# A change to a kernel

A Trainium2 kernel in raw Bass. Each change is traced through the code before it is run; then its result is given, and at the end why.

## The inputs

From the reference program:

~~~python
kernel_name = 'mk_adaln_d2_jaxref_r8_0a7223'
~~~

The reference program's inputs, by name, type and shape:

~~~text
L0_attn_x: float32 [4, 512, 256]
L0_attn_Wq: float32 [256, 256]
L0_attn_Wkv: float32 [32, 256]
L0_attn_Wo: float32 [256, 256]
L0_ffn_router_weight: float32 [64, 256]
L0_ffn_router_bias: float32 [64]
L0_ffn_expert_bias: float32 [64, 256]
L0_c: float32 [4, 256]
L0_wmod: float32 [256, 1536]
L1_attn_Wq: float32 [2048, 256]
L1_attn_Wk: float32 [2048, 256]
L1_attn_Wv: float32 [2048, 256]
L1_attn_Wo: float32 [256, 2048]
L1_attn_gq: float32 [128]
L1_attn_gk: float32 [128]
L1_ffn_lut: float32 [16]
L1_ffn_gate_idx: int32 [688, 256]
L1_ffn_up_idx: int32 [688, 256]
L1_ffn_down_idx: int32 [256, 688]
L1_c: float32 [4, 256]
L1_wmod: float32 [256, 1536]
~~~

## The kernel

This version passes the check below. Parts that the changes do not touch are left out, as marked.

~~~python
from contextlib import ExitStack
import concourse.bass as bass
from concourse import mybir
F32 = mybir.dt.float32
F32R = mybir.dt.float32r
BF16 = mybir.dt.bfloat16
I32 = mybir.dt.int32
ALU = mybir.AluOpType
ACT = mybir.ActivationFunctionType
AX = mybir.AxisListType
P = 128
NB = 4
SEQ = 512
QT = SEQ // P
D = 256
KT = D // P
NH = 16
HD0 = 16
HD1 = 128
HG = 4
NG = NH // HG
ITEMS = HG * QT
NE = 64
TOPK = 8
INTER = 688
MT = -(-INTER // P)
LAST = INTER - (MT - 1) * P
LUT = 16
NMOD = 6
SA, CA, GA, SB, CB, GB = range(NMOD)
EPS = 1e-5
NEWTON = 3
NEG = -1e30
Q_SLOT = (0, 0, 0, 1, 1, 2, 2, 1)
K_SLOT = (0, 1, 2, 0, 1, 0, 1, 2)
SLOTS = len(Q_SLOT)
LAG = 2
LAG1 = 3
SCORE_BANKS = (3, 4, 2)
ORDER = (0, 3, 1, 2)
class Chain:
    def __init__(self, eng, sem):
        self.eng, self.sem, self.base, self.n = eng, sem, 0, 0
    def begin(self, base):
        self.base, self.n = base, 0
    def step(self, ins):
        self.n += 1
        ins.then_inc(self.sem, 1)
        self.eng.wait_ge(self.sem, self.base + self.n)
def rsqrt(dve, ch, y, t, v):
    ch.step(dve.tensor_scalar(t.bitcast(I32), v.bitcast(I32), 1, None, ALU.arith_shift_right))
    ch.step(dve.tensor_scalar(y.bitcast(I32), t.bitcast(I32), -1.0, float(0x5F3759DF), ALU.mult, ALU.add))
    for _ in range(NEWTON):
        ch.step(dve.tensor_tensor(t, y, y, ALU.mult))
        ch.step(dve.scalar_tensor_tensor(out=t, in0=t, scalar=-0.5, in1=v, op0=ALU.mult, op1=ALU.mult))
        ch.step(dve.scalar_tensor_tensor(out=y, in0=t, scalar=1.5, in1=y, op0=ALU.add, op1=ALU.mult))
def f32(ap):
    return ap.bitcast(F32)
def build(nc, a, out):
    x_v = a["x"].rearrange("b (t p) d -> p (b t) d", p=P)
    out_v = out.rearrange("b (t p) d -> p (b t) d", p=P)
    q_parts = nc.dram_tensor("q_parts", (3, D, NB * SEQ), BF16).ap()
    h1_saved = nc.dram_tensor("h1_saved", (NB, P, 2 * KT * SEQ), F32).ap()
    wffn_saved = nc.dram_tensor("wffn_saved", (P, 2 * KT * INTER + MT * D), F32).ap()
    with ExitStack() as top:
        sems = {}
        def sem(name):
            if name not in sems:
                sems[name] = top.enter_context(nc.semaphore(name))
            return sems[name]
        def sb(stack, name, shape, dt=F32):
            return stack.enter_context(nc.sbuf_tensor(name, shape, dt))
        bank = [top.enter_context(nc.psum_tensor(f"bank{i}", [P, 512], F32)) for i in range(8)]
        x = sb(top, "x", [P, NB * QT, D])
        mod1 = sb(top, "mod1", [P, NB, NMOD, D])
        identf = sb(top, "identf", [P, P])
        identb = sb(top, "identb", [P, P], BF16)
        maskb = sb(top, "maskb", [P, P], BF16)
        pad = sb(top, "pad", [P, 32])
        hN = sb(top, "hN", [P, QT, D])
        hH = sb(top, "hH", [P, KT, SEQ], F32R)
        hL = sb(top, "hL", [P, KT, SEQ], F32R)
        stats = sb(top, "stats", [P, QT, 6])
        mv = sb(top, "mv", [P, QT, 2])
        sm = sb(top, "sm", [P, 4, 2 * ITEMS])
        negmax = sb(top, "negmax", [P, ITEMS])
        sums = sb(top, "sums", [P, ITEMS])
        rsum = sb(top, "rsum", [P, ITEMS])
        probs = sb(top, "probs", [P, 4, SEQ])
        ytmp = sb(top, "ytmp", [P, 2, D])
# ... lines 91 to 99 left out
        w0H = sb(s0, "w0H", [P, KT, W0N], F32R)
        w0L = sb(s0, "w0L", [P, KT, W0N], F32R)
        WQ, WK, WV, WO, WR = (slice(o, o + n) for o, n in
                              ((0, D), (D, P), (D + P, HD0), (D + P + HD0, D), (2 * D + P + HD0, NE)))
        ebias = sb(s0, "ebias", [NE, D])
        rbias = sb(s0, "rbias", [P, NE])
# ... lines 106 to 110 left out
        kst = sb(s0, "kst", [P, NB * SEQ], BF16)
        v0 = sb(s0, "v0", [P, NB * QT, HD0])
        qst = sb(s0, "qst", [P, NH * SEQ], BF16)
        pT0 = sb(s0, "pT0", [P, 2, SEQ])
        oTok = sb(s0, "oTok", [P, QT, D])
        oH0 = sb(s0, "oH0", [P, KT, SEQ], F32R)
        oL0 = sb(s0, "oL0", [P, KT, SEQ], F32R)
        lg = sb(s0, "lg", [P, QT, NE])
        ex = sb(s0, "ex", [P, QT, NE])
        rest = sb(s0, "rest", [P, QT, NE])
        top8 = sb(s0, "top8", [P, QT, TOPK])
        rsm = sb(s0, "rsm", [P, 4, QT])
        wT = sb(s0, "wT", [NE, SEQ])
# ... lines 124 to 157 left out
        def xb(b, t, n=1):
            return x[:, bass.ds(b * QT + t, n), :]
        def modb(l, b, c):
            return mod[l][:, bass.ds(b, 1), c, :]
        def mm3(pe, o, wH, wL, mH, mL, start, stop):
            pe.matmul(o, wL, mH, start=start, stop=False)
            pe.matmul(o, wH, mL, start=False, stop=False)
            return pe.matmul(o, wH, mH, start=False, stop=stop)
        class Norm:
# ... lines 167 to 169 left out
            def dve(self, dve, ch, b, r):
                vector_carrier(dve)
                for t in range(QT):
                    last = dve.bn_stats(stats[:, t, :], xb(b, t))
                ch.step(last)
                vector_carrier(dve)
                for t in range(QT):
                    last = dve.bn_aggr(mv[:, t, :], stats[:, t, :])
                ch.step(last)
                ch.step(dve.tensor_scalar(sm[:, 0, 0:QT], mv[:, :, 1], EPS, None, ALU.add))
                rsqrt(dve, ch, sm[:, 2, 0:QT], sm[:, 1, 0:QT], sm[:, 0, 0:QT])
                for t in range(QT):
                    last = dve.tensor_scalar(hN[:, t, :], xb(b, t), mv[:, t, 0:1], sm[:, 2, t:t + 1],
                                             ALU.subtract, ALU.mult)
                ch.step(last)
                m, s = modb(self.layer, b, self.c), modb(self.layer, b, self.s)
                ch.step(dve.tensor_tensor(hN[:, :, :], hN[:, :, :], m.to_broadcast([P, QT, D]), ALU.mult))
                dve.tensor_tensor(hN[:, :, :], hN[:, :, :], s.to_broadcast([P, QT, D]),
                                  ALU.add).then_inc(self.h, 1)
                for k in range(KT):
                    dve.wait_ge(self.hi, r * KT + k + 1)
                    dve.tensor_tensor(hL[:, k, :], bank[6 + k][:, :], f32(hH[:, k, :]),
                                      ALU.subtract).then_inc(self.lo, 1)
            def act(self, act, r, free):
                free()
                for k in range(KT):
                    act.wait_ge(self.tp, r * KT + k + 1)
                    act.activation(hH[:, k, :], bank[6 + k][:, :], ACT.Copy).then_inc(self.hi, 1)
            def pe(self, pe, r):
                pe.wait_ge(self.h, r + 1)
                for k in range(KT):
                    for t in range(QT):
                        last = pe.transpose(bank[6 + k][:, t * P:(t + 1) * P], hN[:, t, k * P:(k + 1) * P],
                                            identf[:, :])
                    last.then_inc(self.tp, 1)
            def wait_ready(self, pe, r):
                pe.wait_ge(self.lo, (r + 1) * KT)
        norm_a0 = Norm("norm_a0", 0, CA, SA)
        norm_f0 = Norm("norm_f0", 0, CB, SB)
        norm_a1 = Norm("norm_a1", 1, CA, SA)
# ... lines 210 to 219 left out
        q_loaded = sem("q_loaded")
        s0_pe, max0, exp0, t0_pe, ev0, pv0, oev0 = map(
            sem, ("scores0", "max0", "exp0", "turned0", "pT0_ready", "pv0", "o0_ready"))
        ot_pe, ot_hi, ot_lo, y0_pe, x0_add = map(sem, ("oT_pe", "oT_hi", "oT_lo", "y0_pe", "x0_added"))
        r_pe, r_nmax, r_exp, r_w, r_tp, r_wT, r_y, r_done = map(
            sem, ("route_pe", "route_max", "route_exp", "route_w", "route_tp", "route_wT", "route_y", "route_done"))
        h1_stored = sem("h1_stored")
# ... lines 227 to 235 left out
        y1_gated, rsum1 = sem("y1_gated"), sem("rsum1")
# ... lines 237 to 240 left out
        def vector_carrier(dve):
            dve.memset(pad[:, carriers[0]:carriers[0] + 1], 0.0)
            carriers[0] += 1
        def tensor_carrier(pe, o):
            pe.matmul(o, identb[:, :], identb[:, :], start=True, stop=True)
        block = top.enter_context(nc.Block())
        @block.sync
        def _(sp):
# ... lines 249 to 258 left out
            with sp.Fori(0, NB) as b:
                for m in range(KT):
                    sp.wait_ge(q_split, (b * KT + m + 1) * 3)
                    for i, part in enumerate((qhi, qmi, qlo)):
                        sp.dma_start(q_parts[i, m * P:(m + 1) * P, bass.ds(b * SEQ, SEQ)],
                                     part[:, m, :]).then_inc(q_stored, 16)
            sp.wait_ge(k_read, NB)
            sp.wait_ge(q_stored, NB * KT * 3 * 16)
            with sp.Fori(0, NB) as b:
                sp.wait_ge(s0_pe, b * NH * QT)
                for s, part in enumerate(Q_SLOT):
                    sp.dma_start(qst[s * HD0:(s + 1) * HD0, :].rearrange("d (h t) -> d h t", h=NH),
                                 q_parts[part].rearrange("(h d) t -> d h t", d=HD0)[:, :, bass.ds(b * SEQ, SEQ)]
                                 ).then_inc(q_loaded, 16)
                sp.wait_ge(norm_a1.lo, (b + 1) * KT)
                sp.dma_start(h1_saved[b, :, 0:KT * SEQ], f32(hH[:, :, :]).rearrange("p k t -> p (k t)")).then_inc(h1_stored, 16)
                sp.dma_start(h1_saved[b, :, KT * SEQ:], f32(hL[:, :, :]).rearrange("p k t -> p (k t)")).then_inc(h1_stored, 16)
            sp.wait_ge(h1_stored, NB * 32)
            sp.wait_ge(gat_dma, 4 * 16)
            sp.dma_start(gqk[:, 0:2], a["gqk"]).then_inc(gqk_ready, 16)
# ... lines 279 to 338 left out
        def _(act):
# ... lines 340 to 343 left out
            with act.Fori(0, NB) as b:
# ... lines 345 to 350 left out
                act.activation(v0[:, bass.ds(b * QT, QT), :], bank[3][:, 0:QT * HD0].rearrange("p (t d) -> p t d", d=HD0),
                               ACT.Copy).then_inc(v_read, 1)
            with act.Fori(0, NB) as b:
                with act.Fori(0, NG) as g:
                    it = b * NG + g
                    for i in range(ITEMS):
                        n = (i % QT + 1) * P
                        act.wait_ge(max0, it * ITEMS + i + 1)
                        act.wait_ge(t0_pe, it * ITEMS + max(i - 2, 0))
                        act.activation(probs[:, i % 3, 0:n], bank[i % 3][:, 0:n], ACT.Exp,
                                       bias=negmax[:, i:i + 1], accum_out=sums[:, i:i + 1]).then_inc(exp0, 1)
                for k in range(KT):
                    act.wait_ge(ot_pe, b * KT + k + 1)
                    act.wait_ge(y0_pe, b * 2)
                    act.activation(oH0[:, k, :], bank[k][:, :], ACT.Copy).then_inc(ot_hi, 1)
                norm_f0.act(act, b, lambda: act.wait_ge(h1_stored, b * 32))
                act.wait_ge(r_nmax, b + 1)
                for t in range(QT):
                    act.activation(ex[:, t, :], lg[:, t, :], ACT.Exp, bias=rsm[:, 0, t:t + 1],
                                   accum_out=rsm[:, 1, t:t + 1]).then_inc(r_exp, 1)
                act.wait_ge(r_tp, b + 1)
                act.activation(wT[:, :], bank[5][0:NE, :], ACT.Copy).then_inc(r_wT, 1)
                norm_a1.act(act, b, lambda: act.wait_ge(r_pe, b + 1))
            act.wait_ge(h1_stored, NB * 32)
            act.wait_ge(gqk_ready, 16)
            act.activation(gqk[:, 2:3], gqk[:, 0:1], ACT.Copy, scale=gqk[:, 1:2]).then_inc(gqk_ready, 1)
            act.wait_ge(gqk_ready, 17)
            act.activation(gqk[:, 2:3], gqk[:, 2:3], ACT.Copy, scale=HD1 ** -0.5).then_inc(gqk_ready, 1)
# ... lines 379 to 439 left out
        def _(dve):
# ... lines 441 to 473 left out
            with dve.Fori(0, NB) as b:
# ... lines 475 to 495 left out
                dve.scalar_tensor_tensor(out=kst[:, bass.ds(b * SEQ, SEQ)], in0=hb, scalar=kmask[:, 0:1], in1=lo,
                                         op0=ALU.mult, op1=ALU.add).then_inc(k_read, 1)
            assert ch.n == NA_STEPS, ch.n
            ch = chains[2]
            with dve.Fori(0, NB) as b:
                with dve.Fori(0, NG) as g:
                    it = b * NG + g
                    for s in range(ITEMS + LAG):
                        if s < ITEMS:
                            i, n = s, (s % QT + 1) * P
                            dve.wait_ge(s0_pe, it * ITEMS + i + 1)
                            dve.tensor_reduce(negmax[:, i:i + 1], bank[i % 3][:, 0:n], AX.X, ALU.max,
                                              negate=True).then_inc(max0, 1)
                        i = s - LAG
                        if i >= 0:
                            n = (i % QT + 1) * P
                            dve.wait_ge(t0_pe, it * ITEMS + i + 1)
                            dve.wait_ge(pv0, it * ITEMS + max(i - 1, 0))
                            dve.tensor_copy(pT0[:, i % 2, 0:n], bank[3 + i % 2][:, 0:n]).then_inc(ev0, 1)
                    dve.wait_ge(exp0, (it + 1) * ITEMS)
                    dve.reciprocal(rsum[:, :], sums[:, :]).then_inc(oev0, 1)
                    dve.wait_ge(oev0, it * 2 + 1)
                    dve.wait_ge(pv0, (it + 1) * ITEMS)
                    dve.wait_ge(ot_pe, b * KT)
                    dve.tensor_tensor(
                        oTok[:, :, bass.ds(g * HG * HD0, HG * HD0)].rearrange("p t (h d) -> p h t d", d=HD0),
                        bank[5][:, 0:ITEMS * HD0].rearrange("p (h t d) -> p h t d", h=HG, d=HD0),
                        rsum[:, :].rearrange("p (h t one) -> p h t one", h=HG, one=1).to_broadcast([P, HG, QT, HD0]),
                        ALU.mult).then_inc(oev0, 1)
                ch.begin(b * NB0_STEPS)
                for k in range(KT):
                    dve.wait_ge(ot_hi, b * KT + k + 1)
                    dve.tensor_tensor(oL0[:, k, :], bank[k][:, :], f32(oH0[:, k, :]), ALU.subtract).then_inc(ot_lo, 1)
                for t2 in range(2):
                    dve.wait_ge(y0_pe, b * 2 + t2 + 1)
                    ch.step(dve.tensor_tensor(ytmp[:, :, :], bank[2 + t2][:, :].rearrange("p (t d) -> p t d", d=D),
                                              modb(0, b, GA).to_broadcast([P, 2, D]), ALU.mult))
                    ch.step(dve.tensor_tensor(xb(b, 2 * t2, 2), xb(b, 2 * t2, 2), ytmp[:, :, :], ALU.add))
                norm_f0.dve(dve, ch, b, b)
                dve.wait_ge(r_pe, b + 1)
                ch.step(dve.tensor_tensor(lg[:, :, :], bank[4][:, 0:QT * NE].rearrange("p (t e) -> p t e", e=NE),
                                          rbias[:, :].rearrange("p (one e) -> p one e", one=1).to_broadcast([P, QT, NE]), ALU.add))
                dve.tensor_reduce(rsm[:, 0, :], lg[:, :, :], AX.X, ALU.max, negate=True).then_inc(r_nmax, 1)
                dve.wait_ge(r_exp, (b + 1) * QT)
                vector_carrier(dve)
                for t in range(QT):
                    last = dve.max(top8[:, t, :], ex[:, t, :])
                ch.step(last)
                vector_carrier(dve)
                for t in range(QT):
                    last = dve.match_replace(rest[:, t, :], top8[:, t, :], ex[:, t, :], 0.0)
                ch.step(last)
                ch.step(dve.tensor_tensor(ex[:, :, :], ex[:, :, :], rest[:, :, :], ALU.subtract))
                ch.step(dve.reciprocal(rsm[:, 2, :], rsm[:, 1, :]))
                ch.step(dve.tensor_reduce(rsm[:, 3, :], ex[:, :, :], AX.X, ALU.add))
                ch.step(dve.tensor_tensor(rsm[:, 3, :], rsm[:, 3, :], rsm[:, 2, :], ALU.mult))
                dve.tensor_tensor(ex[:, :, :], ex[:, :, :], rsm[:, 2, :].rearrange("p (t one) -> p t one", one=1).to_broadcast([P, QT, NE]),
                                  ALU.mult).then_inc(r_w, 1)
                dve.wait_ge(r_y, b + 1)
                for t in range(QT):
                    y = bank[t // 2][:, (t % 2) * D:(t % 2 + 1) * D]
                    ch.step(dve.scalar_tensor_tensor(out=hN[:, t, :], in0=hN[:, t, :], scalar=rsm[:, 3, t:t + 1], in1=y,
                                                     op0=ALU.mult, op1=ALU.add))
                ch.step(dve.tensor_tensor(hN[:, :, :], hN[:, :, :], modb(0, b, GB).to_broadcast([P, QT, D]), ALU.mult))
                dve.tensor_tensor(xb(b, 0, QT), xb(b, 0, QT), hN[:, :, :], ALU.add).then_inc(r_done, 1)
                dve.wait_ge(r_done, b + 1)
                norm_a1.dve(dve, ch, b, b)
            assert ch.n == NB0_STEPS, ch.n
            ch = chains[3]
            def add_y1(it, b):
                for t2 in range(2):
                    dve.wait_ge(y1_pe, it * 2 + t2 + 1)
                    dve.tensor_tensor(ytmp[:, :, :], bank[5 + t2][:, :].rearrange("p (t d) -> p t d", d=D),
                                      modb(1, b, GA).to_broadcast([P, 2, D]), ALU.mult).then_inc(y1_gated, 1)
                    dve.wait_ge(y1_gated, it * 2 + t2 + 1)
                    dve.tensor_tensor(xb(b, 2 * t2, 2), xb(b, 2 * t2, 2), ytmp[:, :, :], ALU.add).then_inc(x1_add, 1)
                    dve.wait_ge(x1_add, it * 2 + t2 + 1)
# ... lines 573 to 658 left out
        def _(pe):
# ... lines 660 to 696 left out
            with pe.Fori(0, NB) as b:
                with pe.Fori(0, NG) as g:
                    it = b * NG + g
                    pe.wait_ge(q_loaded, (b + 1) * SLOTS * 16)
                    pe.wait_ge(r_done, b)
                    for s in range(ITEMS + 3):
                        if s < ITEMS:
                            i, h, t = s, s // QT, s % QT
                            n = (t + 1) * P
                            pe.wait_ge(exp0, it * ITEMS + max(i - 2, 0))
                            pe.matmul(bank[i % 3][:, 0:n], qst[:, bass.ds((g * HG + h) * SEQ + t * P, P)],
                                      kst[:, bass.ds(b * SEQ, n)], start=True, stop=False)
                            pe.matmul(bank[i % 3][:, t * P:n], identb[:, :], maskb[:, :], start=False,
                                      stop=True).then_inc(s0_pe, 1)
                        i = s - LAG
                        if 0 <= i < ITEMS:
                            t = i % QT
                            pe.wait_ge(exp0, it * ITEMS + i + 1)
                            pe.wait_ge(ev0, it * ITEMS + max(i - 1, 0))
                            for k in range(t + 1):
                                last = pe.transpose(bank[3 + i % 2][:, k * P:(k + 1) * P],
                                                    probs[:, i % 3, k * P:(k + 1) * P], identf[:, :])
                            last.then_inc(t0_pe, 1)
                        i = s - LAG - 1
                        if i >= 0:
                            t = i % QT
                            pe.wait_ge(ev0, it * ITEMS + i + 1)
                            if i == 0:
                                pe.wait_ge(oev0, it * 2)
                            for k in range(t + 1):
                                last = pe.matmul(bank[5][:, i * HD0:(i + 1) * HD0], pT0[:, i % 2, k * P:(k + 1) * P],
                                                 v0[:, bass.ds(b * QT + k, 1), :], start=(k == 0), stop=(k == t))
                            last.then_inc(pv0, 1)
                pe.wait_ge(oev0, (b + 1) * NG * 2)
                for k in range(KT):
                    for t in range(QT):
                        last = pe.transpose(bank[k][:, t * P:(t + 1) * P], oTok[:, t, k * P:(k + 1) * P], identf[:, :])
                    last.then_inc(ot_pe, 1)
                pe.wait_ge(ot_lo, (b + 1) * KT)
                for t in range(QT):
                    rows = slice(t * P, (t + 1) * P)
                    for k in range(KT):
                        last = mm3(pe, bank[2 + t // 2][:, (t % 2) * D:(t % 2 + 1) * D], oH0[:, k, rows], oL0[:, k, rows],
                                   w0H[:, k, WO], w0L[:, k, WO], k == 0, k == KT - 1)
                    if t % 2:
                        last.then_inc(y0_pe, 1)
                norm_f0.pe(pe, b)
                norm_f0.wait_ready(pe, b)
                for t in range(QT):
                    rows = slice(t * P, (t + 1) * P)
                    for k in range(KT):
                        last = mm3(pe, bank[4][:, t * NE:(t + 1) * NE], hH[:, k, rows], hL[:, k, rows],
                                   w0H[:, k, WR], w0L[:, k, WR], k == 0, k == KT - 1)
                last.then_inc(r_pe, 1)
                pe.wait_ge(r_w, b + 1)
                tensor_carrier(pe, bank[5][:, 0:P])
                for t in range(QT):
                    last = pe.transpose(bank[5][0:NE, t * P:(t + 1) * P], ex[:, t, :], identf[:, :])
                last.then_inc(r_tp, 1)
                pe.wait_ge(r_wT, b + 1)
                for t in range(QT):
                    last = pe.matmul(bank[t // 2][:, (t % 2) * D:(t % 2 + 1) * D], wT[:, t * P:(t + 1) * P], ebias[:, :],
                                     start=True, stop=True)
                last.then_inc(r_y, 1)
                norm_a1.pe(pe, b)
                norm_a1.wait_ready(pe, b)
            def out_proj1(it):
                pe.wait_ge(o1_lo, (it + 1) * HG)
                for t in range(QT):
# ... lines 766 to 853 left out
RSQRT_STEPS = 2 + 3 * NEWTON
NORM_STEPS = 2 + 1 + RSQRT_STEPS + 1 + 1
NA_STEPS = NORM_STEPS + KT + 6
NB0_STEPS = 4 + NORM_STEPS + 1 + 2 + 4 + QT + 1 + NORM_STEPS
N1_STEPS = 5 + 1 + RSQRT_STEPS
N2_STEPS = NORM_STEPS + 2
def kernel(**inputs):
# ... lines 861 to 865 left out
    for s, part in enumerate(K_SLOT):
# ... lines 867 to 869 left out
    arrays = {
# ... lines 871 to 875 left out
        "wk0": np.tile(wk.T, (1, SLOTS)),
# ... lines 877 to 892 left out
    aps = {k: nc.dram_tensor(f"in_{k}", v.shape, mybir.dt.from_np(v.dtype), kind="ExternalInput").ap()
           for k, v in arrays.items()}
    out = nc.dram_tensor("out", (NB, SEQ, D), F32, kind="ExternalOutput").ap()
# ... lines 896 to 899 left out
~~~

## The check

Each version is built for the chip and then run in the instruction-level simulator with its race detector on. The run must end, and the outputs must be finite and agree with the reference within bounds. A version can fail by a data race, a semaphore race, a deadlock, NaN or inf, wrong values, a read of memory that it has not written, or a refusal by the build. The simulator fills memory that was never written with NaN and refuses most reads of bytes that still belong to an earlier tile. The race detector takes semaphore waits and drains, with what follows from them, as order. Queue order serves between TensorE's matmuls and transposes, except in the row-tile case below; on another engine it does not order a compute instruction's write after an earlier compute instruction's read, whatever the distance. It also counts as data races, when nothing orders them, two engines on one PSUM bank and 32-partition quadrant, reads included; two matmuls from different row tiles of one tiling mode into one bank and quadrant; and two Pool instructions in which different Q7 cores both read or both write the same 16 partitions, the cores being counted from each operand's start partition. A wait on an engine's compute instruction covers its earlier compute instructions. Most reads of SBUF or PSUM bytes last written under another tensor's name are refused, padding included.

## Change 1, to the kernel above

~~~diff
--- before.py
+++ after.py
@@ -20,6 +20,7 @@
 HG = 4
 NG = NH // HG
 ITEMS = HG * QT
+ITEMS0 = NH * QT
 NE = 64
 TOPK = 8
 INTER = 688
@@ -28,6 +29,7 @@
 LUT = 16
 NMOD = 6
 SA, CA, GA, SB, CB, GB = range(NMOD)
+NORM_PARTS = 6
 EPS = 1e-5
 NEWTON = 3
 NEG = -1e30
@@ -83,9 +85,9 @@
         stats = sb(top, "stats", [P, QT, 6])
         mv = sb(top, "mv", [P, QT, 2])
         sm = sb(top, "sm", [P, 4, 2 * ITEMS])
-        negmax = sb(top, "negmax", [P, ITEMS])
-        sums = sb(top, "sums", [P, ITEMS])
-        rsum = sb(top, "rsum", [P, ITEMS])
+        negmax = sb(top, "negmax", [P, ITEMS0])
+        sums = sb(top, "sums", [P, ITEMS0])
+        rsum = sb(top, "rsum", [P, ITEMS0])
         probs = sb(top, "probs", [P, 4, SEQ])
         ytmp = sb(top, "ytmp", [P, 2, D])
         s0 = ExitStack()
@@ -168,28 +170,37 @@
                 self.layer, self.c, self.s = layer, c, s
                 self.h, self.tp, self.hi, self.lo = (sem(f"{name}_{w}") for w in ("h", "tp", "hi", "lo"))
             def dve(self, dve, ch, b, r):
-                vector_carrier(dve)
-                for t in range(QT):
-                    last = dve.bn_stats(stats[:, t, :], xb(b, t))
-                ch.step(last)
-                vector_carrier(dve)
-                for t in range(QT):
-                    last = dve.bn_aggr(mv[:, t, :], stats[:, t, :])
-                ch.step(last)
-                ch.step(dve.tensor_scalar(sm[:, 0, 0:QT], mv[:, :, 1], EPS, None, ALU.add))
-                rsqrt(dve, ch, sm[:, 2, 0:QT], sm[:, 1, 0:QT], sm[:, 0, 0:QT])
-                for t in range(QT):
-                    last = dve.tensor_scalar(hN[:, t, :], xb(b, t), mv[:, t, 0:1], sm[:, 2, t:t + 1],
-                                             ALU.subtract, ALU.mult)
-                ch.step(last)
+                for part in range(NORM_PARTS):
+                    self.dve_part(part, dve, ch, b, r)
+            def dve_part(self, part, dve, ch, b, r):
                 m, s = modb(self.layer, b, self.c), modb(self.layer, b, self.s)
-                ch.step(dve.tensor_tensor(hN[:, :, :], hN[:, :, :], m.to_broadcast([P, QT, D]), ALU.mult))
-                dve.tensor_tensor(hN[:, :, :], hN[:, :, :], s.to_broadcast([P, QT, D]),
-                                  ALU.add).then_inc(self.h, 1)
-                for k in range(KT):
-                    dve.wait_ge(self.hi, r * KT + k + 1)
-                    dve.tensor_tensor(hL[:, k, :], bank[6 + k][:, :], f32(hH[:, k, :]),
-                                      ALU.subtract).then_inc(self.lo, 1)
+                if part == 0:
+                    vector_carrier(dve)
+                    for t in range(QT):
+                        last = dve.bn_stats(stats[:, t, :], xb(b, t))
+                    ch.step(last)
+                elif part == 1:
+                    vector_carrier(dve)
+                    for t in range(QT):
+                        last = dve.bn_aggr(mv[:, t, :], stats[:, t, :])
+                    ch.step(last)
+                    ch.step(dve.tensor_scalar(sm[:, 0, 0:QT], mv[:, :, 1], EPS, None, ALU.add))
+                    rsqrt(dve, ch, sm[:, 2, 0:QT], sm[:, 1, 0:QT], sm[:, 0, 0:QT])
+                elif part == 2:
+                    for t in range(QT):
+                        last = dve.tensor_scalar(hN[:, t, :], xb(b, t), mv[:, t, 0:1], sm[:, 2, t:t + 1],
+                                                 ALU.subtract, ALU.mult)
+                    ch.step(last)
+                elif part == 3:
+                    ch.step(dve.tensor_tensor(hN[:, :, :], hN[:, :, :], m.to_broadcast([P, QT, D]), ALU.mult))
+                elif part == 4:
+                    dve.tensor_tensor(hN[:, :, :], hN[:, :, :], s.to_broadcast([P, QT, D]),
+                                      ALU.add).then_inc(self.h, 1)
+                else:
+                    for k in range(KT):
+                        dve.wait_ge(self.hi, r * KT + k + 1)
+                        dve.tensor_tensor(hL[:, k, :], bank[6 + k][:, :], f32(hH[:, k, :]),
+                                          ALU.subtract).then_inc(self.lo, 1)
             def act(self, act, r, free):
                 free()
                 for k in range(KT):
@@ -233,6 +244,7 @@
         s1_pe, max1, exp1, nrm1, t1_pe, ev1, pv1, o1_hi, o1_lo, y1_pe, x1_add = map(
             sem, ("scores1", "max1", "exp1", "normed1", "turned1", "pT1_ready", "pv1", "o1_hi", "o1_lo",
                   "y1_pe", "x1_added"))
+        rsum0 = sem("rsum0")
         y1_gated, rsum1 = sem("y1_gated"), sem("rsum1")
         f_loaded, f_zero, f_hi, f_lo = map(sem, ("f_loaded", "f_zero", "f_hi", "f_lo"))
         gu_pe, f_silu, f_h, f_hhi, f_hlo, y2_pe, x2_add, stored = map(
@@ -264,15 +276,17 @@
                                      part[:, m, :]).then_inc(q_stored, 16)
             sp.wait_ge(k_read, NB)
             sp.wait_ge(q_stored, NB * KT * 3 * 16)
-            with sp.Fori(0, NB) as b:
-                sp.wait_ge(s0_pe, b * NH * QT)
+            def load_q(b, g):
                 for s, part in enumerate(Q_SLOT):
-                    sp.dma_start(qst[s * HD0:(s + 1) * HD0, :].rearrange("d (h t) -> d h t", h=NH),
-                                 q_parts[part].rearrange("(h d) t -> d h t", d=HD0)[:, :, bass.ds(b * SEQ, SEQ)]
+                    sp.dma_start(qst[s * HD0:(s + 1) * HD0, g * HG * SEQ:(g + 1) * HG * SEQ].rearrange("d (h t) -> d h t", h=HG),
+                                 q_parts[part].rearrange("(h d) t -> d h t", d=HD0)[:, g * HG:(g + 1) * HG, bass.ds(b * SEQ, SEQ)]
                                  ).then_inc(q_loaded, 16)
-                sp.wait_ge(norm_a1.lo, (b + 1) * KT)
-                sp.dma_start(h1_saved[b, :, 0:KT * SEQ], f32(hH[:, :, :]).rearrange("p k t -> p (k t)")).then_inc(h1_stored, 16)
-                sp.dma_start(h1_saved[b, :, KT * SEQ:], f32(hL[:, :, :]).rearrange("p k t -> p (k t)")).then_inc(h1_stored, 16)
+            for g in range(NG):
+                load_q(0, g)
+            with sp.Fori(1, NB) as b:
+                for g in range(NG):
+                    sp.wait_ge(s0_pe, (b - 1) * ITEMS0 + (g + 1) * ITEMS)
+                    load_q(b, g)
             sp.wait_ge(h1_stored, NB * 32)
             sp.wait_ge(gat_dma, 4 * 16)
             sp.dma_start(gqk[:, 0:2], a["gqk"]).then_inc(gqk_ready, 16)
@@ -350,27 +364,42 @@
                 act.wait_ge(qkv_pe, (b + 1) * (KT + 2))
                 act.activation(v0[:, bass.ds(b * QT, QT), :], bank[3][:, 0:QT * HD0].rearrange("p (t d) -> p t d", d=HD0),
                                ACT.Copy).then_inc(v_read, 1)
-            with act.Fori(0, NB) as b:
-                with act.Fori(0, NG) as g:
-                    it = b * NG + g
-                    for i in range(ITEMS):
-                        n = (i % QT + 1) * P
-                        act.wait_ge(max0, it * ITEMS + i + 1)
-                        act.wait_ge(t0_pe, it * ITEMS + max(i - 2, 0))
-                        act.activation(probs[:, i % 3, 0:n], bank[i % 3][:, 0:n], ACT.Exp,
-                                       bias=negmax[:, i:i + 1], accum_out=sums[:, i:i + 1]).then_inc(exp0, 1)
-                for k in range(KT):
+            def after0(n, b):
+                if n in (3, 4):
+                    k = n - 3
                     act.wait_ge(ot_pe, b * KT + k + 1)
                     act.wait_ge(y0_pe, b * 2)
-                    act.activation(oH0[:, k, :], bank[k][:, :], ACT.Copy).then_inc(ot_hi, 1)
-                norm_f0.act(act, b, lambda: act.wait_ge(h1_stored, b * 32))
-                act.wait_ge(r_nmax, b + 1)
-                for t in range(QT):
-                    act.activation(ex[:, t, :], lg[:, t, :], ACT.Exp, bias=rsm[:, 0, t:t + 1],
-                                   accum_out=rsm[:, 1, t:t + 1]).then_inc(r_exp, 1)
-                act.wait_ge(r_tp, b + 1)
-                act.activation(wT[:, :], bank[5][0:NE, :], ACT.Copy).then_inc(r_wT, 1)
-                norm_a1.act(act, b, lambda: act.wait_ge(r_pe, b + 1))
+                    act.activation(oH0[:, k, :], bank[6 + k][:, :], ACT.Copy).then_inc(ot_hi, 1)
+                elif n == 20:
+                    norm_f0.act(act, b, lambda: act.wait_ge(h1_stored, b * 32))
+                elif n == 28:
+                    act.wait_ge(r_nmax, b + 1)
+                    for t in range(QT):
+                        act.activation(ex[:, t, :], lg[:, t, :], ACT.Exp, bias=rsm[:, 0, t:t + 1],
+                                       accum_out=rsm[:, 1, t:t + 1]).then_inc(r_exp, 1)
+                elif n == 37:
+                    act.wait_ge(r_tp, b + 1)
+                    act.activation(wT[:, :], bank[7][0:NE, :], ACT.Copy).then_inc(r_wT, 1)
+                elif n == 54:
+                    norm_a1.act(act, b, lambda: act.wait_ge(r_pe, b + 1))
+                elif n == 58:
+                    act.wait_ge(norm_a1.lo, (b + 1) * KT)
+                    act.dma_start(h1_saved[b, :, 0:KT * SEQ], f32(hH[:, :, :]).rearrange("p k t -> p (k t)")).then_inc(h1_stored, 16)
+                    act.dma_start(h1_saved[b, :, KT * SEQ:], f32(hL[:, :, :]).rearrange("p k t -> p (k t)")).then_inc(h1_stored, 16)
+            def attend0(b, after):
+                for i in range(ITEMS0):
+                    n = (i % QT + 1) * P
+                    act.wait_ge(max0, b * ITEMS0 + i + 1)
+                    act.wait_ge(t0_pe, b * ITEMS0 + max(i - 3, 0))
+                    act.activation(probs[:, i % 4, 0:n], bank[i % 3][:, 0:n], ACT.Exp,
+                                   bias=negmax[:, i:i + 1], accum_out=sums[:, i:i + 1]).then_inc(exp0, 1)
+                    if after is not None:
+                        after0(i, after)
+            attend0(0, None)
+            with act.Fori(1, NB) as b:
+                attend0(b, b - 1)
+            for n in range(ITEMS0):
+                after0(n, NB - 1)
             act.wait_ge(h1_stored, NB * 32)
             act.wait_ge(gqk_ready, 16)
             act.activation(gqk[:, 2:3], gqk[:, 0:1], ACT.Copy, scale=gqk[:, 1:2]).then_inc(gqk_ready, 1)
@@ -497,70 +526,98 @@
                                          op0=ALU.mult, op1=ALU.add).then_inc(k_read, 1)
             assert ch.n == NA_STEPS, ch.n
             ch = chains[2]
-            with dve.Fori(0, NB) as b:
-                with dve.Fori(0, NG) as g:
-                    it = b * NG + g
-                    for s in range(ITEMS + LAG):
-                        if s < ITEMS:
-                            i, n = s, (s % QT + 1) * P
-                            dve.wait_ge(s0_pe, it * ITEMS + i + 1)
-                            dve.tensor_reduce(negmax[:, i:i + 1], bank[i % 3][:, 0:n], AX.X, ALU.max,
-                                              negate=True).then_inc(max0, 1)
-                        i = s - LAG
-                        if i >= 0:
-                            n = (i % QT + 1) * P
-                            dve.wait_ge(t0_pe, it * ITEMS + i + 1)
-                            dve.wait_ge(pv0, it * ITEMS + max(i - 1, 0))
-                            dve.tensor_copy(pT0[:, i % 2, 0:n], bank[3 + i % 2][:, 0:n]).then_inc(ev0, 1)
-                    dve.wait_ge(exp0, (it + 1) * ITEMS)
-                    dve.reciprocal(rsum[:, :], sums[:, :]).then_inc(oev0, 1)
-                    dve.wait_ge(oev0, it * 2 + 1)
-                    dve.wait_ge(pv0, (it + 1) * ITEMS)
-                    dve.wait_ge(ot_pe, b * KT)
-                    dve.tensor_tensor(
-                        oTok[:, :, bass.ds(g * HG * HD0, HG * HD0)].rearrange("p t (h d) -> p h t d", d=HD0),
-                        bank[5][:, 0:ITEMS * HD0].rearrange("p (h t d) -> p h t d", h=HG, d=HD0),
-                        rsum[:, :].rearrange("p (h t one) -> p h t one", h=HG, one=1).to_broadcast([P, HG, QT, HD0]),
-                        ALU.mult).then_inc(oev0, 1)
-                ch.begin(b * NB0_STEPS)
-                for k in range(KT):
+            def after0(n, b):
+                if n == 0:
+                    ch.begin(b * NB0_STEPS)
+                elif n in (4, 5):
+                    k = n - 4
                     dve.wait_ge(ot_hi, b * KT + k + 1)
-                    dve.tensor_tensor(oL0[:, k, :], bank[k][:, :], f32(oH0[:, k, :]), ALU.subtract).then_inc(ot_lo, 1)
-                for t2 in range(2):
+                    dve.tensor_tensor(oL0[:, k, :], bank[6 + k][:, :], f32(oH0[:, k, :]), ALU.subtract).then_inc(ot_lo, 1)
+                elif n in (9, 10):
+                    t2 = n - 9
                     dve.wait_ge(y0_pe, b * 2 + t2 + 1)
-                    ch.step(dve.tensor_tensor(ytmp[:, :, :], bank[2 + t2][:, :].rearrange("p (t d) -> p t d", d=D),
+                    ch.step(dve.tensor_tensor(ytmp[:, :, :], bank[6 + t2][:, :].rearrange("p (t d) -> p t d", d=D),
                                               modb(0, b, GA).to_broadcast([P, 2, D]), ALU.mult))
                     ch.step(dve.tensor_tensor(xb(b, 2 * t2, 2), xb(b, 2 * t2, 2), ytmp[:, :, :], ALU.add))
-                norm_f0.dve(dve, ch, b, b)
-                dve.wait_ge(r_pe, b + 1)
-                ch.step(dve.tensor_tensor(lg[:, :, :], bank[4][:, 0:QT * NE].rearrange("p (t e) -> p t e", e=NE),
-                                          rbias[:, :].rearrange("p (one e) -> p one e", one=1).to_broadcast([P, QT, NE]), ALU.add))
-                dve.tensor_reduce(rsm[:, 0, :], lg[:, :, :], AX.X, ALU.max, negate=True).then_inc(r_nmax, 1)
-                dve.wait_ge(r_exp, (b + 1) * QT)
-                vector_carrier(dve)
-                for t in range(QT):
-                    last = dve.max(top8[:, t, :], ex[:, t, :])
-                ch.step(last)
-                vector_carrier(dve)
-                for t in range(QT):
-                    last = dve.match_replace(rest[:, t, :], top8[:, t, :], ex[:, t, :], 0.0)
-                ch.step(last)
-                ch.step(dve.tensor_tensor(ex[:, :, :], ex[:, :, :], rest[:, :, :], ALU.subtract))
-                ch.step(dve.reciprocal(rsm[:, 2, :], rsm[:, 1, :]))
-                ch.step(dve.tensor_reduce(rsm[:, 3, :], ex[:, :, :], AX.X, ALU.add))
-                ch.step(dve.tensor_tensor(rsm[:, 3, :], rsm[:, 3, :], rsm[:, 2, :], ALU.mult))
-                dve.tensor_tensor(ex[:, :, :], ex[:, :, :], rsm[:, 2, :].rearrange("p (t one) -> p t one", one=1).to_broadcast([P, QT, NE]),
-                                  ALU.mult).then_inc(r_w, 1)
-                dve.wait_ge(r_y, b + 1)
-                for t in range(QT):
-                    y = bank[t // 2][:, (t % 2) * D:(t % 2 + 1) * D]
-                    ch.step(dve.scalar_tensor_tensor(out=hN[:, t, :], in0=hN[:, t, :], scalar=rsm[:, 3, t:t + 1], in1=y,
-                                                     op0=ALU.mult, op1=ALU.add))
-                ch.step(dve.tensor_tensor(hN[:, :, :], hN[:, :, :], modb(0, b, GB).to_broadcast([P, QT, D]), ALU.mult))
-                dve.tensor_tensor(xb(b, 0, QT), xb(b, 0, QT), hN[:, :, :], ALU.add).then_inc(r_done, 1)
-                dve.wait_ge(r_done, b + 1)
-                norm_a1.dve(dve, ch, b, b)
-            assert ch.n == NB0_STEPS, ch.n
+                elif 11 <= n < 11 + NORM_PARTS - 1:
+                    norm_f0.dve_part(n - 11, dve, ch, b, b)
+                elif n == 21:
+                    norm_f0.dve_part(NORM_PARTS - 1, dve, ch, b, b)
+                elif n == 26:
+                    dve.wait_ge(r_pe, b + 1)
+                    ch.step(dve.tensor_tensor(lg[:, :, :], bank[6][:, 0:QT * NE].rearrange("p (t e) -> p t e", e=NE),
+                                              rbias[:, :].rearrange("p (one e) -> p one e", one=1).to_broadcast([P, QT, NE]), ALU.add))
+                    dve.tensor_reduce(rsm[:, 0, :], lg[:, :, :], AX.X, ALU.max, negate=True).then_inc(r_nmax, 1)
+                elif n == 30:
+                    dve.wait_ge(r_exp, (b + 1) * QT)
+                    vector_carrier(dve)
+                    for t in range(QT):
+                        last = dve.max(top8[:, t, :], ex[:, t, :])
+                    ch.step(last)
+                elif n == 31:
+                    vector_carrier(dve)
+                    for t in range(QT):
+                        last = dve.match_replace(rest[:, t, :], top8[:, t, :], ex[:, t, :], 0.0)
+                    ch.step(last)
+                elif n == 32:
+                    ch.step(dve.tensor_tensor(ex[:, :, :], ex[:, :, :], rest[:, :, :], ALU.subtract))
+                    ch.step(dve.reciprocal(rsm[:, 2, :], rsm[:, 1, :]))
+                elif n == 33:
+                    ch.step(dve.tensor_reduce(rsm[:, 3, :], ex[:, :, :], AX.X, ALU.add))
+                    ch.step(dve.tensor_tensor(rsm[:, 3, :], rsm[:, 3, :], rsm[:, 2, :], ALU.mult))
+                    dve.tensor_tensor(ex[:, :, :], ex[:, :, :], rsm[:, 2, :].rearrange("p (t one) -> p t one", one=1).to_broadcast([P, QT, NE]),
+                                      ALU.mult).then_inc(r_w, 1)
+                elif n == 40:
+                    dve.wait_ge(r_y, b + 1)
+                    for t in range(QT):
+                        y = bank[6 + t // 2][:, (t % 2) * D:(t % 2 + 1) * D]
+                        last = dve.scalar_tensor_tensor(out=hN[:, t, :], in0=hN[:, t, :], scalar=rsm[:, 3, t:t + 1], in1=y,
+                                                        op0=ALU.mult, op1=ALU.add)
+                    ch.step(last)
+                elif n == 41:
+                    ch.step(dve.tensor_tensor(hN[:, :, :], hN[:, :, :], modb(0, b, GB).to_broadcast([P, QT, D]), ALU.mult))
+                elif n == 42:
+                    ch.step(dve.tensor_tensor(xb(b, 0, QT), xb(b, 0, QT), hN[:, :, :], ALU.add))
+                elif 44 <= n < 44 + NORM_PARTS - 1:
+                    norm_a1.dve_part(n - 44, dve, ch, b, b)
+                elif n == 55:
+                    norm_a1.dve_part(NORM_PARTS - 1, dve, ch, b, b)
+                    assert ch.n == NB0_STEPS, ch.n
+            def attend0(b, after):
+                for s in range(ITEMS0 + LAG + 2):
+                    if s < ITEMS0:
+                        i, n = s, (s % QT + 1) * P
+                        dve.wait_ge(s0_pe, b * ITEMS0 + i + 1)
+                        dve.tensor_reduce(negmax[:, i:i + 1], bank[i % 3][:, 0:n], AX.X, ALU.max,
+                                          negate=True).then_inc(max0, 1)
+                    i = s - LAG
+                    if 0 <= i < ITEMS0:
+                        n = (i % QT + 1) * P
+                        dve.wait_ge(t0_pe, b * ITEMS0 + i + 1)
+                        dve.wait_ge(pv0, b * ITEMS0 + max(i - 1, 0))
+                        dve.tensor_copy(pT0[:, i % 2, 0:n], bank[3 + i % 2][:, 0:n]).then_inc(ev0, 1)
+                        if i % ITEMS == ITEMS - 1:
+                            of = slice(i + 1 - ITEMS, i + 1)
+                            dve.reciprocal(rsum[:, of], sums[:, of]).then_inc(rsum0, 1)
+                    i = s - LAG - 2
+                    if i >= 0 and i % ITEMS == ITEMS - 1:
+                        g, of = i // ITEMS, slice(i + 1 - ITEMS, i + 1)
+                        dve.wait_ge(rsum0, b * NG + g + 1)
+                        dve.wait_ge(pv0, b * ITEMS0 + i + 1)
+                        if g == 0:
+                            dve.wait_ge(ot_pe, b * KT)
+                        dve.tensor_tensor(
+                            oTok[:, :, g * HG * HD0:(g + 1) * HG * HD0].rearrange("p t (h d) -> p h t d", d=HD0),
+                            bank[5][:, 0:ITEMS * HD0].rearrange("p (h t d) -> p h t d", h=HG, d=HD0),
+                            rsum[:, of].rearrange("p (h t one) -> p h t one", h=HG, one=1).to_broadcast([P, HG, QT, HD0]),
+                            ALU.mult).then_inc(oev0, 1)
+                    if after is not None and s < ITEMS0:
+                        after0(s, after)
+            attend0(0, None)
+            with dve.Fori(1, NB) as b:
+                attend0(b, b - 1)
+            for n in range(ITEMS0):
+                after0(n, NB - 1)
             ch = chains[3]
             def add_y1(it, b):
                 for t2 in range(2):
@@ -694,72 +751,85 @@
                 last.then_inc(qkv_pe, 1)
             pe.wait_ge(k_read, NB)
             pe.wait_ge(v_read, NB)
-            with pe.Fori(0, NB) as b:
-                with pe.Fori(0, NG) as g:
-                    it = b * NG + g
-                    pe.wait_ge(q_loaded, (b + 1) * SLOTS * 16)
-                    pe.wait_ge(r_done, b)
-                    for s in range(ITEMS + 3):
-                        if s < ITEMS:
-                            i, h, t = s, s // QT, s % QT
-                            n = (t + 1) * P
-                            pe.wait_ge(exp0, it * ITEMS + max(i - 2, 0))
-                            pe.matmul(bank[i % 3][:, 0:n], qst[:, bass.ds((g * HG + h) * SEQ + t * P, P)],
-                                      kst[:, bass.ds(b * SEQ, n)], start=True, stop=False)
-                            pe.matmul(bank[i % 3][:, t * P:n], identb[:, :], maskb[:, :], start=False,
-                                      stop=True).then_inc(s0_pe, 1)
-                        i = s - LAG
-                        if 0 <= i < ITEMS:
-                            t = i % QT
-                            pe.wait_ge(exp0, it * ITEMS + i + 1)
-                            pe.wait_ge(ev0, it * ITEMS + max(i - 1, 0))
-                            for k in range(t + 1):
-                                last = pe.transpose(bank[3 + i % 2][:, k * P:(k + 1) * P],
-                                                    probs[:, i % 3, k * P:(k + 1) * P], identf[:, :])
-                            last.then_inc(t0_pe, 1)
-                        i = s - LAG - 1
-                        if i >= 0:
-                            t = i % QT
-                            pe.wait_ge(ev0, it * ITEMS + i + 1)
-                            if i == 0:
-                                pe.wait_ge(oev0, it * 2)
-                            for k in range(t + 1):
-                                last = pe.matmul(bank[5][:, i * HD0:(i + 1) * HD0], pT0[:, i % 2, k * P:(k + 1) * P],
-                                                 v0[:, bass.ds(b * QT + k, 1), :], start=(k == 0), stop=(k == t))
-                            last.then_inc(pv0, 1)
-                pe.wait_ge(oev0, (b + 1) * NG * 2)
-                for k in range(KT):
-                    for t in range(QT):
-                        last = pe.transpose(bank[k][:, t * P:(t + 1) * P], oTok[:, t, k * P:(k + 1) * P], identf[:, :])
-                    last.then_inc(ot_pe, 1)
-                pe.wait_ge(ot_lo, (b + 1) * KT)
-                for t in range(QT):
-                    rows = slice(t * P, (t + 1) * P)
+            def after0(n, b):
+                if n == 1:
+                    pe.wait_ge(oev0, (b + 1) * NG)
                     for k in range(KT):
-                        last = mm3(pe, bank[2 + t // 2][:, (t % 2) * D:(t % 2 + 1) * D], oH0[:, k, rows], oL0[:, k, rows],
-                                   w0H[:, k, WO], w0L[:, k, WO], k == 0, k == KT - 1)
-                    if t % 2:
-                        last.then_inc(y0_pe, 1)
-                norm_f0.pe(pe, b)
-                norm_f0.wait_ready(pe, b)
-                for t in range(QT):
-                    rows = slice(t * P, (t + 1) * P)
-                    for k in range(KT):
-                        last = mm3(pe, bank[4][:, t * NE:(t + 1) * NE], hH[:, k, rows], hL[:, k, rows],
-                                   w0H[:, k, WR], w0L[:, k, WR], k == 0, k == KT - 1)
-                last.then_inc(r_pe, 1)
-                pe.wait_ge(r_w, b + 1)
-                tensor_carrier(pe, bank[5][:, 0:P])
-                for t in range(QT):
-                    last = pe.transpose(bank[5][0:NE, t * P:(t + 1) * P], ex[:, t, :], identf[:, :])
-                last.then_inc(r_tp, 1)
-                pe.wait_ge(r_wT, b + 1)
-                for t in range(QT):
-                    last = pe.matmul(bank[t // 2][:, (t % 2) * D:(t % 2 + 1) * D], wT[:, t * P:(t + 1) * P], ebias[:, :],
-                                     start=True, stop=True)
-                last.then_inc(r_y, 1)
-                norm_a1.pe(pe, b)
-                norm_a1.wait_ready(pe, b)
+                        for t in range(QT):
+                            last = pe.transpose(bank[6 + k][:, t * P:(t + 1) * P], oTok[:, t, k * P:(k + 1) * P], identf[:, :])
+                        last.then_inc(ot_pe, 1)
+                elif n == 7:
+                    pe.wait_ge(ot_lo, (b + 1) * KT)
+                    for t in range(QT):
+                        rows = slice(t * P, (t + 1) * P)
+                        for k in range(KT):
+                            last = mm3(pe, bank[6 + t // 2][:, (t % 2) * D:(t % 2 + 1) * D], oH0[:, k, rows], oL0[:, k, rows],
+                                       w0H[:, k, WO], w0L[:, k, WO], k == 0, k == KT - 1)
+                        if t % 2:
+                            last.then_inc(y0_pe, 1)
+                elif n == 18:
+                    norm_f0.pe(pe, b)
+                elif n == 24:
+                    norm_f0.wait_ready(pe, b)
+                    for t in range(QT):
+                        rows = slice(t * P, (t + 1) * P)
+                        for k in range(KT):
+                            last = mm3(pe, bank[6][:, t * NE:(t + 1) * NE], hH[:, k, rows], hL[:, k, rows],
+                                       w0H[:, k, WR], w0L[:, k, WR], k == 0, k == KT - 1)
+                    last.then_inc(r_pe, 1)
+                elif n == 35:
+                    pe.wait_ge(r_w, b + 1)
+                    tensor_carrier(pe, bank[7][:, 0:P])
+                    for t in range(QT):
+                        last = pe.transpose(bank[7][0:NE, t * P:(t + 1) * P], ex[:, t, :], identf[:, :])
+                    last.then_inc(r_tp, 1)
+                elif n == 38:
+                    pe.wait_ge(r_wT, b + 1)
+                    for t in range(QT):
+                        last = pe.matmul(bank[6 + t // 2][:, (t % 2) * D:(t % 2 + 1) * D], wT[:, t * P:(t + 1) * P], ebias[:, :],
+                                         start=True, stop=True)
+                    last.then_inc(r_y, 1)
+                elif n == 52:
+                    norm_a1.pe(pe, b)
+            def attend0(b, after):
+                for s in range(ITEMS0 + LAG + 1):
+                    if s < ITEMS0:
+                        i, h, t = s, s // QT, s % QT
+                        n = (t + 1) * P
+                        if i % ITEMS == 0:
+                            pe.wait_ge(q_loaded, (b * NG + i // ITEMS + 1) * SLOTS * 16)
+                        pe.wait_ge(exp0, b * ITEMS0 + max(i - 2, 0))
+                        pe.matmul(bank[i % 3][:, 0:n], qst[:, h * SEQ + t * P:h * SEQ + n],
+                                  kst[:, bass.ds(b * SEQ, n)], start=True, stop=False)
+                        pe.matmul(bank[i % 3][:, t * P:n], identb[:, :], maskb[:, :], start=False,
+                                  stop=True).then_inc(s0_pe, 1)
+                    i = s - LAG
+                    if 0 <= i < ITEMS0:
+                        t = i % QT
+                        pe.wait_ge(exp0, b * ITEMS0 + i + 1)
+                        pe.wait_ge(ev0, b * ITEMS0 + max(i - 1, 0))
+                        for k in range(t + 1):
+                            last = pe.transpose(bank[3 + i % 2][:, k * P:(k + 1) * P],
+                                                probs[:, i % 4, k * P:(k + 1) * P], identf[:, :])
+                        last.then_inc(t0_pe, 1)
+                    i = s - LAG - 1
+                    if i >= 0:
+                        t = i % QT
+                        pe.wait_ge(ev0, b * ITEMS0 + i + 1)
+                        if i % ITEMS == 0:
+                            pe.wait_ge(oev0, b * NG + i // ITEMS)
+                        c = i % ITEMS * HD0
+                        for k in range(t + 1):
+                            last = pe.matmul(bank[5][:, c:c + HD0], pT0[:, i % 2, k * P:(k + 1) * P],
+                                             v0[:, bass.ds(b * QT + k, 1), :], start=(k == 0), stop=(k == t))
+                        last.then_inc(pv0, 1)
+                    if after is not None and s < ITEMS0:
+                        after0(s, after)
+            attend0(0, None)
+            with pe.Fori(1, NB) as b:
+                attend0(b, b - 1)
+            for n in range(ITEMS0):
+                after0(n, NB - 1)
             def out_proj1(it):
                 pe.wait_ge(o1_lo, (it + 1) * HG)
                 for t in range(QT):
@@ -854,7 +924,7 @@
 RSQRT_STEPS = 2 + 3 * NEWTON
 NORM_STEPS = 2 + 1 + RSQRT_STEPS + 1 + 1
 NA_STEPS = NORM_STEPS + KT + 6
-NB0_STEPS = 4 + NORM_STEPS + 1 + 2 + 4 + QT + 1 + NORM_STEPS
+NB0_STEPS = 4 + NORM_STEPS + 1 + 2 + 4 + 3 + NORM_STEPS
 N1_STEPS = 5 + 1 + RSQRT_STEPS
 N2_STEPS = NORM_STEPS + 2
 def kernel(**inputs):
~~~

### Trace

1. Hunks in order.
- Constants: `ITEMS0` = 64, `NORM_PARTS` = 6.
- `negmax`, `sums`, `rsum` grow from 16 to 64 columns.
- `Norm.dve` is cut into six `dve_part` pieces.
- A semaphore `rsum0` is added.
- SP: the q load is cut into four column groups of `qst`, counted on `q_loaded`; the `h1_saved` stores leave SP.
- ACT, DVE, PE: `attend0(b, after)` runs 64 items with `after0(n, b-1)` interleaved. The tail moves to banks 6 and 7, `probs` uses four slots, and ACT issues the stores.
- `NB0_STEPS`: `QT + 1` becomes 3.

2. Space: three buffers gain 48 fp32 columns each, 576 bytes per partition. The total is not printed, and the growth is small.

3. Step count. n=9,10 give 4. Norm parts 0 to 3 give 1 + 13 + 1 + 1 = 16, with `RSQRT_STEPS` = 11. n=26 gives 1, n=30,31 give 2, n=32,33 give 4, n=40 to 42 give 3, norm_a1 gives 16. The sum 46 equals the new `NB0_STEPS`. `ch.begin` runs at n=0 in both traced copies, so the assert at n=55 holds.

4. `vector_carrier` advances `carriers[0]` per traced call. The tail is now traced twice, so its calls rise from 6 to 12 against the 32 columns of `pad`. The start value and the stage-1 calls are left out, so nothing is concluded.

5. Score banks 0 to 2. PE item i waits `exp0 >= b*64 + max(i-2,0)`: item 3 needs items 0..0 done, which frees bank 0. Items 0 to 2 of the next batch wait for all 64. Item 63 used bank 0, and item 0 takes bank 0 only after `exp0` 64. Sound.

6. `probs[:, i % 4]`: ACT waits `t0_pe >= i-3`, so item 4 has item 0 transposed. Banks 3 and 4: PE waits `ev0 >= i-1`, so item 2 has item 0 copied. `pT0`: DVE waits `pv0 >= i-1`, so item 2 has item 0 consumed. All three close.

7. `sums`: is the removed `exp0` wait missed by the reciprocal at i=15? DVE has waited `t0_pe >= 16`, and PE's sixteenth transpose waited `exp0 >= 16`. Ordered. `rsum` rewritten next batch after a read on the same engine: before it, DVE waits `pv0 >= b*64+14`, and PE's item 0 waited `oev0 >= b*NG`, so the old reads are done.

8. Bank 5: PE item 16 waits `oev0 >= b*NG + 1`. DVE emits that `oTok` write at s=19, and PE reaches pv item 16 at s=19 after score 19 and transpose 17, which are what DVE needs. No cycle. The last `oTok` is at s=67, inside the 68 trips.

9. Banks 6 and 7 across batches. Is the removed `norm_a1.wait_ready` needed? PE's n=1 for the next batch waits `oev0 >= (b+1)*NG`; that final `oTok` follows DVE's n=55 subtraction of the preceding tail. It covers the reads. Within a tail: transposes, `ot_hi`, `ot_lo`, y0 at n=7, DVE reads at 9 and 10, `h` at 15, PE at 18, `lo` at 21, router at 24 on bank 6, `r_w` before bank 7 at 35, `r_wT` before n=38, DVE reads at 40, then `h` before n=52. Every reuse has a wait.

10. Deadlock by slots: PE 1, ACT 3/4, DVE 4/5, PE 7, DVE 9/10, DVE 15, PE 18, ACT 20, DVE 21, PE 24, DVE 26, ACT 28, DVE 30, DVE 33, PE 35, ACT 37, PE 38, DVE 40, DVE 48, PE 52, ACT 54, DVE 55, ACT 58. Equal slots occur once: DVE n=4 waits on ACT n=3, and DVE n=5 on ACT n=4, where ACT's exp(4) needs only DVE's reduce(4), issued before n=5. No cycle.

11. `hH` and `hL`: ACT n=20 waits `h1_stored >= b*32`. Two DMAs of 16 per batch make 32, and only those issued so far can be pending, so this count is exact. The stores wait `norm_a1.lo >= (b+1)*KT`, which covers both buffers.

12. q loads. Batch 0 on SP is `for g in range(NG): load_q(0, g)` with no wait between groups. Each group is 8 DMAs, each `.then_inc(q_loaded, 16)`, so 32 DMAs and 512 counts may be in flight at once.

13. PE before item 0 waits `q_loaded >= (0*NG + 0 + 1) * SLOTS * 16` = 128. Which increments can meet it? Group 0 gives 128, but groups 1 to 3 add up to 384 to the same semaphore concurrently. Is completion ordered by the SP queue? The Trainium skill's DMA page says that completion is not FIFO per issuing engine, that a DMA's engines finish independently, and that with two in-flight DMAs on one semaphore the wait can pass before the earlier has fully landed. So 128 can be reached while some slot of group 0 lacks bytes.

14. Does another line order it? PE's preceding waits are `k_read` and `v_read`, and neither covers the q loads into `qst`. Waits 256 and 384 have the same defect; 512 is exact only if no batch-1 load is issued yet. But SP issues `load_q(1, 0)` after `s0_pe >= 16`, possibly before PE reaches item 48, so those counts can meet 512 too.

15. The old code issued 8 DMAs per batch, and the next batch's loads waited `s0_pe >= b*NH*QT`, after PE had passed `q_loaded >= b*128`. Every wait there was for the total issued. The change removed that exactness.

16. WAR on `qst`: `load_q(b, g)` waits `s0_pe >= (b-1)*64 + (g+1)*16`, so group g's old columns have been read. That side is sound.

17. Weighing. Tail, banks and counts close. The fault is that `q_loaded` at 128 can be met by increments of different groups, at batch 0's first item. The unordered read of `qst` is its consequence and could be named as a data race, but the ambiguous wait comes first. The remaining doubt is whether the detector treats one queue's DMAs as completing in order. The forecast is a semaphore race on `q_loaded`.

Verdict before the run: it fails with a semaphore race (chance of passing: 17 in 100).

### Result

The version failed with a semaphore race.

~~~text
SemaphoreRace: PE (I-4334) waits for semaphore $142 q_loaded >= 128, which can be met by SP (I-118) (incremented it to 16), SP (I-119) (incremented it to 32), SP (I-120) (incremented it to 48), SP (I-121) (incremented it to 64), SP (I-122) (incremented it to 80), SP (I-123) (incremented it to 96), SP (I-124) (incremented it to 112), SP (I-125) (incremented it to 128) and also by SP (I-123) (incremented it to 96), SP (I-124) (incremented it to 112), SP (I-125) (incremented it to 128), SP (I-126) (incremented it to 144), SP (I-127) (incremented it to 160), SP (I-128) (incremented it to 176), SP (I-129) (incremented it to 192), SP (I-130) (incremented it to 208): on hardware the wait may pass after either.
~~~

## Trying a fix

Step 13 found this: PE (I-4334) waits for q_loaded >= 128, met by SP I-118 to I-125 or by I-123 to I-130, so group 1 increments can replace missing group 0 ones. One semaphore per column group restores exact waits at 256, 384 and 512 too.

~~~diff
--- before.py
+++ after.py
@@ -229,5 +229,5 @@
             sem, ("qkv_pe", "q_scaled", "q_split", "q_stored", "k_read", "v_read"))
         dchain = [sem(f"dve_chain{i}") for i in range(6)]
-        q_loaded = sem("q_loaded")
+        q_loaded = [sem(f"q_loaded{g}") for g in range(NG)]
         s0_pe, max0, exp0, t0_pe, ev0, pv0, oev0 = map(
             sem, ("scores0", "max0", "exp0", "turned0", "pT0_ready", "pv0", "o0_ready"))
@@ -281,5 +281,5 @@
                     sp.dma_start(qst[s * HD0:(s + 1) * HD0, g * HG * SEQ:(g + 1) * HG * SEQ].rearrange("d (h t) -> d h t", h=HG),
                                  q_parts[part].rearrange("(h d) t -> d h t", d=HD0)[:, g * HG:(g + 1) * HG, bass.ds(b * SEQ, SEQ)]
-                                 ).then_inc(q_loaded, 16)
+                                 ).then_inc(q_loaded[g], 16)
             for g in range(NG):
                 load_q(0, g)
@@ -798,5 +798,5 @@
                         n = (t + 1) * P
                         if i % ITEMS == 0:
-                            pe.wait_ge(q_loaded, (b * NG + i // ITEMS + 1) * SLOTS * 16)
+                            pe.wait_ge(q_loaded[i // ITEMS], (b + 1) * SLOTS * 16)
                         pe.wait_ge(exp0, b * ITEMS0 + max(i - 2, 0))
                         pe.matmul(bank[i % 3][:, 0:n], qst[:, h * SEQ + t * P:h * SEQ + n],
~~~

Each semaphore gains 8 * 16 = 128 per batch, exactly what PE waits for. The next load_q of that group follows s0_pe >= (b - 1) * ITEMS0 + (g + 1) * ITEMS, hence follows PE's wait. SBUF is unchanged and three semaphores are added. The remaining risk is a second fault in the interleaved tail or a left-out stage-1 line that relied on the removed wait_ready or r_done; the printed waits otherwise close. Chance of passing: 79 in 100.

The patched version passed the check.

The run confirms the cause and the forecast: with one semaphore per group, the check passes. It was not run on a chip. The patch cures the fault and gives up no overlap; it costs three more semaphores. The first-batch counts 256, 384 and 512 become 128 on each group's own semaphore. The forecast's risk about stage 1 was a guess at left-out lines and did not come true.

## Why change 1 failed

The rule comes from the Trainium skill's DMA page: when DMAs in flight share a semaphore, a later one's engine completions can fill the count while an earlier one has not fully landed. That page reports stale data seen on trn2 from this, so the fault is real on a chip: the score matmul could read `qst` before all of its bytes have landed. Before the change, `sp.wait_ge(s0_pe, b * NH * QT)` left only one batch's eight loads outstanding.

The trace in hindsight. The forecast was right, and steps 12 and 13 decided it. Step 10 has two false claims. "Equal slots occur once" is wrong: ACT's slot 3 feeds DVE's 4 and ACT's 4 feeds DVE's 5, so no feeding pair is equal. "needs only DVE's reduce(4)" is wrong: that exp also waits `t0_pe >= b*64 + 1`. Its no-cycle conclusion agrees with the patched version, which passed. Step 4 rested on left-out lines and concluded nothing. The doubt in step 17, whether the checker takes one queue's DMAs as completing in order, is settled: it does not. The further ambiguous waits of step 14 were never reported on their own; the patched version removes them too.

To carry over. When a load is split into groups so that consumption can start earlier, check whether a wait for a partial count on a shared DMA semaphore can be filled by a later group. The wait is safe when every increment beyond the awaited total is ordered after the wait, or after the increments that it counts. A semaphore per group is one way to get this, provided that the next loads on that semaphore are ordered so too, as here by the wait on `s0_pe`.
